# A change to a kernel

A Trainium2 kernel in raw Bass. Each change is traced through the code before it is run; then its result is given, and at the end why.

## The kernel

This version passes the check below. Parts that the changes do not touch are left out, as marked.

~~~python
import math
from contextlib import ExitStack
from itertools import product
import numpy as np
import concourse.bass as bass
from concourse import mybir
F32 = mybir.dt.float32
F32R = mybir.dt.float32r
BF16 = mybir.dt.bfloat16
ALU = mybir.AluOpType
ACT = mybir.ActivationFunctionType
AX = mybir.AxisListType
P = 128
B, S, D = 32, 64, 256
NT = B * S // P
DC = D // P
H, DH = 16, 16
NP = H // 2
SLOTS = 2
# ... lines 20 to 22 left out
DCX = 64
FF = 1024
ROUND = 1.5 * 2.0 ** 23
LOWEST = -(2.0 - 2.0 ** -7) * 2.0 ** 127
LEAD = 2
class Steps:
    def __init__(self, engine, sem):
        self.engine, self.sem, self.base, self.n = engine, sem, 0, 0
# ... lines 31 to 40 left out
def rounds(engine, first, order, start=lambda r: None):
# ... lines 42 to 54 left out
def staggered(engine, first, body, start=lambda r: None):
    def at(r, g, ahead):
        return r + (g + ahead) // SLOTS, (g + ahead) % SLOTS
    for stage, tile in first:
        stage(*at(0, 0, tile))
    peel = -(-max(ahead for _, ahead in body) // SLOTS)
    with engine.Fori(0, ROUNDS - peel) as r:
        start(r)
        for g in range(SLOTS):
            for stage, ahead in body:
                stage(*at(r, g, ahead))
    start(ROUNDS - peel)
    for r in range(ROUNDS - peel, ROUNDS):
        for g in range(SLOTS):
# ... lines 69 to 75 stand in the diff
    stats = [sb(f"{name}_stats{g}", [P, 6]) for g in G]
    mv = [sb(f"{name}_mv{g}", [P, 3]) for g in G]
    rstd = [sb(f"{name}_rstd{g}", [P, 1]) for g in G]
    xn = [sb(f"{name}_xn{g}", [P, D]) for g in G]
    xnT = [sb(f"{name}_xnT{g}", [P, DC, P]) for g in G]
    qT = [sb(f"{name}_qT{g}", [P, DC, P]) for g in G]
    kbd = [sb(f"{name}_kbd{g}", [P, DC, 4, P]) for g in G]
    vbd = [sb(f"{name}_vbd{g}", [P, 2, NP, 2 * DH]) for g in G]
    prob = [sb(f"{name}_prob{g}", [P, H, S]) for g in G]
# ... lines 85 to 88 left out
    front = [pb(f"{name}_front{g}", [P, 512]) for g in G]
# ... lines 90 to 93 left out
    if kind == "bias":
        added = sb(f"{name}_added", [P, D])
        bk4 = sb(f"{name}_bk4", [P, DC, 4])
# ... lines 97 to 106 left out
    s_qk = sem("attention_qk_made")
# ... lines 108 to 119 left out
    s_y = sem("attention_out_made")
    s_x = sem("attention_x_updated")
    s_zero = sem("attention_zeros_set")
    s_bo = sem("attention_bias_made")
# ... lines 124 to 129 stand in the diff
    def is_first(r):
        return isinstance(r, int) and r == 0
    def upto(r, g):
        return r * SLOTS + before + g + 1
# ... lines 134 to 145 stand in the diff
                        pool.wait_ge(s_qk, two_before(r, g))
                        pool.wait_ge(s_v, two_before(r, g))
                        pool.tensor_copy(ctxT[g][:, :], w["ctx"][:, bass.ds((r * SLOTS + g) * P, P)])\
                            .then_inc(s_ctx, 1)
                    pool.wait_ge(s_var, upto(r, g))
                    pool.tensor_tensor(rstd[g][:, :], mv[g][:, 1:2], const["minus_half"][:, 0:1], ALU.pow)\
                        .then_inc(s_rstd, 1)
# ... lines 153 to 158 stand in the diff
            if nth == 0:
                pe.sem_inc(s_qk, LEAD)
                pe.sem_inc(s_v, LEAD)
            def turn_x(r, g):
                pe.wait_ge(s_xn, upto(r, g))
                if not is_first(r):
                    pe.wait_ge(s_kbd, upto(r - 1, g))
                for c in range(DC):
                    last = pe.transpose(front[g][:, c * P:(c + 1) * P], xn[g][:, c * P:(c + 1) * P], ident[:, :])
                last.then_inc(s_xT, 1)
            def bank_free(r, g):
                if not (isinstance(r, int) and r * SLOTS + g < 3):
                    pe.wait_ge(s_x, two_before(r, g) - 1)
            def project_qk(r, g):
                if kind != "rope":
                    bank_free(r, g)
                pe.wait_ge(s_xTc, upto(r, g))
# ... lines 176 to 184 left out
                else:
                    pe.wait_ge(s_ctx, upto(r, g))
# ... lines 187 to 193 left out
                last.then_inc(s_qk, 1)
# ... lines 195 to 208 left out
            def turn_qk(r, g):
                bank_free(r, g)
                pe.wait_ge(s_qkc, r * SLOTS + g + 1)
                for c in range(2 * DC):
                    last = pe.transpose(front[g][:, c * P:(c + 1) * P], qk[g][:, c * P:(c + 1) * P], ident[:, :])
                last.then_inc(s_qkT, 1)
            def scores(r, g):
                pe.wait_ge(s_kbd, upto(r, g))
                for u in range(2):
                    pe.matmul(score[g][:, u, :], identb[:, :], maskb[:, :].unsqueeze(1).broadcast_to([P, 8, S]),
                              start=True, stop=False, skip_group_check=True)
                for c in range(DC):
                    for u in range(2):
                        rows = slice(S * u, S * u + S)
# ... lines 223 to 227 left out
            def turn_probs(r, g):
                pe.wait_ge(s_exp, upto(r, g))
# ... lines 230 to 233 left out
            def values(r, g):
                pe.wait_ge(s_pTc, upto(r, g))
# ... lines 236 to 246 left out
            def out(r, g):
                last_tile = isinstance(r, int) and r * SLOTS + g == NT - 1
                pe.wait_ge(s_on, upto(r, g))
                pe.wait_ge(s_vc, upto(r, g) if last_tile else upto(r, g) + 1)
                for c in range(DC):
# ... lines 252 to 258 stand in the diff
                                     start=(c == 0), stop=(c == DC - 1))
                last.then_inc(s_bo, 1)
                pe.wait_ge(s_boc, 1)
            if kind == "rope":
                staggered(pe, ((turn_x, 0), (turn_x, 1), (project_qk, 0), (project_qk, 1), (turn_qk, 0), (turn_qk, 1),
# ... lines 264 to 273 left out
        def _(act):
            def keep_xT(r, g):
                act.wait_ge(s_xT, upto(r, g))
                act.copy(xnT[g][:, :, :], front[g][:, 0:D]).then_inc(s_xTc, 1)
            def keep_v(r, g):
                act.wait_ge(s_v, LEAD + upto(r, g))
                if is_first(r):
                    act.wait_ge(s_zero, SLOTS * (nth + 1))
# ... lines 282 to 284 left out
            def keep_qk(r, g):
                if kind == "rope":
                    act.wait_ge(s_qkT, r * SLOTS + g + 1)
                else:
                    act.wait_ge(s_qk, LEAD + upto(r, g))
# ... lines 290 to 302 stand in the diff
                    for i in range(4):
                        last = act.activation(kbd[g][:, :, i, :], kT, ACT.Identity, scale=head4[:, i:i + 1])
                last.then_inc(s_kbd, 1)
            def exps(r, g):
                act.wait_ge(s_shift, upto(r, g))
                act.activation(prob[g][:, :, :], prob[g][:, :, :], ACT.Exp, scale=DH ** -0.5).then_inc(s_exp, 1)
            def keep_probT(r, g):
# ... lines 310 to 319 stand in the diff
                          ((keep_probT, 0), (keep_xT, 2), (exps, 1), (keep_qk, 2), (keep_v, 2)))
        @block.vector
        def _(dve):
# ... lines 323 to 334 stand in the diff
                step.done(dve.bn_aggr(mv[g][:, 0:2], stats[g][:, :]))
                dve.tensor_scalar(mv[g][:, 1:2], mv[g][:, 1:2], EPS, None, ALU.add).then_inc(s_var, 1)
            def normalise(r, g):
                x = x_all[:, bass.ds(r * SLOTS + g, 1), :]
                dve.wait_ge(s_rstd, upto(r, g))
                if not is_first(r):
                    dve.wait_ge(s_xT, upto(r - 1, g))
# ... lines 342 to 347 stand in the diff
                sn = w["sin"][:, :].rearrange("p (n e) -> p n e", e=2)
                dve.tensor_tensor(t1[g][:, :], front[g][:, :], w["cos"][:, :], ALU.mult)
                dve.tensor_tensor(t2p[:, :, 0], fp[:, :, 1], sn[:, :, 0], ALU.mult)
                step.done(dve.tensor_tensor(t2p[:, :, 1], fp[:, :, 0], sn[:, :, 1], ALU.mult))
                dve.tensor_tensor(qk[g][:, :], t1[g][:, :], t2[g][:, :], ALU.add).then_inc(s_qkc, 1)
            def shift(r, g):
                dve.wait_ge(s_sc, upto(r, g))
# ... lines 355 to 358 left out
            def scale_heads(r, g):
                dve.wait_ge(s_o, upto(r, g))
                step.done(dve.reciprocal(rden[g][:, :], score[g][:, 0, D:2 * D]))
                dve.tensor_tensor(headsT[g][:, :, :], score[g][:, 0, 0:D].rearrange("p (c t) -> p c t", c=DC),
                                  rden[g][:, :].rearrange("p (c t) -> p c t", c=DC), ALU.mult).then_inc(s_on, 1)
            def update_x(r, g):
                dve.wait_ge(s_y, upto(r, g))
                if kind == "bias":
                    dve.wait_ge(s_xb, r * SLOTS + g + 1)
                x = x_all[:, bass.ds(r * SLOTS + g, 1), :].rearrange("p a (b d) -> p (a b) d", b=2)
                dve.tensor_tensor(x, vps[1 - g][:, :, P:D], x, ALU.add).then_inc(s_x, 1)
            def start(r):
                step.start(r * SLOTS * tile_steps + steps_before + steps_ahead)
            step.start(steps_before)
            if kind == "rope":
# ... lines 374 to 379 stand in the diff
                                (shift, 0), (gather, 3)),
                          ((shift, 1), (normalise, 3), (scale_heads, 0), (gather, 4), (update_x, 0)),
                          start)
    return steps_before + NT * tile_steps
CH, CK, CQ = 16, 128, 192
HALF = CQ // 2
CP = CH // 2
QW = CP * S
SKP = 1608
KQ = SKP // 4
NKT = -(-SK // P)
# ... lines 391 to 394 left out
def context_weights(sb, prep_sb, sem, a):
    kept = (sb("cx_wbig", [P, DC, CP, 2 * CQ]), sb("cx_mw", [P, CP, 2, 3, DCX]), sb("cx_wvo", [P, CP, D]))
    tables = (sb("cx_tab", [P, 2, 3, S]), sb("cx_kcos", [P, NKT, DCX]), sb("cx_ksin", [P, NKT, DCX]))
# ... lines 398 to 400 left out
    arrived = {kind: (sem(f"cx_{kind}_loaded"), 32) for kind in ("big", "rotated", "values")}
    arrived["tables"] = (sem("cx_tables_loaded"), 48)
    raw = {key: prep_sb(f"cx_{key}", shape) for key, shape in shapes.items()}
    pairs = [(raw[key][tuple(slice(None) for _ in shape)], a[f"cx_{key}"], arrived[kinds[key]][0])
# ... lines 405 to 409 left out
def absorbing_jobs(raw, wbig, mw, wvo):
    wq, wkcq, wqrT, wkrT, wkckv, woT = (raw[key] for key in ("wq", "wkcq", "wqrT", "wkrT", "wkckv", "woT"))
    def big(pe, o, n):
        j, c = divmod(n, DC)
        for e in range(2):
            last = pe.matmul(o[:, e * CQ:(e + 1) * CQ], wq[:, 2 * j + e, c * P:(c + 1) * P],
                             wkcq[:, 2 * j + e, :], start=True, stop=True)
        return last
    def rotated(pe, o, j):
        wide = [(0, 0, slice(0, P), slice(0, P)), (1, 2, slice(0, P), slice(0, P))]
        narrow = [(0, 1, slice(0, 64), slice(P, CQ)), (1, 1, slice(64, P), slice(P, CQ))]
        for pieces in (wide, narrow) if j % 2 == 0 else (narrow, wide):
            for cs, (e, tile, rows, cols) in product(range(2), pieces):
                at = (cs * 3 + tile) * DCX
                last = pe.matmul(o[rows, at:at + DCX], wqrT[:, 2 * j + e, cs, cols], wkrT[:, 2 * j + e, :],
                                 start=True, stop=True)
        return last
    def values(pe, o, j):
        for e in range(2):
            last = pe.matmul(o[DCX * e:DCX * e + DCX, 0:D], wkckv[:, 2 * j + e, :], woT[:, 2 * j + e, :],
                             start=True, stop=True)
        return last
    jobs = [(big, n, wbig[:, n % DC, n // DC, :], 2 * CQ, "big") for n in range(CP * DC)]
# ... lines 433 to 439 stand in the diff
    kr = sb("cx_kr", [P, NKT, DCX])
    khl = sb("cx_khl", [P, NKT, 2, DCX])
    kp = [sb(f"cx_kp{i}", [P, SKT], F32R) for i in range(2)]
# ... lines 443 to 450 left out
    rstd = sb("cx_rstd", [P, 1])
    xn = sb("cx_xn", [P, D])
    xnT = sb("cx_xnT", [P, DC, P])
# ... lines 454 to 460 stand in the diff
    mhalf = sb("cx_mhalf", [P, PIECES // 2, 2])
    nmax = sb("cx_nmax", [P, PIECES // 2])
    nmh = sb("cx_nmh", [P, PIECES // 2], BF16)
# ... lines 464 to 507 left out
    s_x = sem("cx_x_updated")
# ... lines 509 to 541 left out
    def is_first(n):
        return isinstance(n, int) and n == 0
    with nc.Block() as block:
        @block.sync
        def _(sp):
            def fetch(n):
                sp.dma_start(ctx[:, :, :], a["cx_ctxN"][bass.ds(n, 1), :, :, :]).then_inc(s_ctx, 16)
                sp.dma_start(ctxr[:, :, :], a["cx_ctxrN"][bass.ds(n, 1), :, :, :]).then_inc(s_ctx, 16)
            def move(n, e):
                sp.wait_ge(s_kp, KROUNDS * (n + 1))
                if not isinstance(n, int) or n >= 2:
                    sp.wait_ge(s_st, (n - 1) * 2 * NKT)
                sp.dma_start(k1[e][:, :].bitcast(F32), kp[e][:, 0:SKP].bitcast(F32)).then_inc(s_kd[e], 16)
                sp.dma_start(k2[e][0:DCX, :].bitcast(F32), kp[e][0:DCX, 0:SKP].bitcast(F32)).then_inc(s_kd[e], 16)
            def before():
                fetch(0)
                sp.wait_ge(s_kr, 1)
                fetch(1)
                sp.wait_ge(s_set, 6)
                move(0, 0)
                sp.wait_ge(s_kr, 2)
                fetch(2)
            def batch(n, t, e, more, next, far):
                if next:
                    move(n + 1, 1 - e)
                if far:
                    sp.wait_ge(s_kr, n + 3)
                    fetch(n + 3)
            batches(sp, before, batch)
        @block.gpsimd
        def _(pool):
            def rotate(n, part):
# ... lines 574 to 576 left out
                else:
                    pool.tensor_tensor(ctxr[:, :, :], ctxr[:, :, :], ksin[:, :, :], ALU.mult).then_inc(s_rope, 1)
            def sum_keys(n):
# ... lines 580 to 582 left out
                pool.tensor_tensor(kr[:, :, :], ctx[:, :, :], ctxr[:, :, :], ALU.add).then_inc(s_kr, 1)
# ... lines 584 to 586 left out
            def root(t):
                pool.wait_ge(s_var, t + 1)
                pool.tensor_tensor(rstd[:, :], mv[:, 1:2], const["minus_half"][:, 0:1], ALU.pow).then_inc(s_rstd, 1)
            def add(n, kt):
# ... lines 591 to 597 left out
                pool.tensor_tensor(acc[rows, :, :], sofar, prob[slot(kt)][rows, :, :], ALU.add).then_inc(s_acc, 1)
# ... lines 599 to 632 left out
        def _(pe):
# ... lines 634 to 756 left out
            def batch(n, t, e, more, next, far):
                for kt in range(NKT):
# ... lines 759 to 784 left out
                    if 0 <= kt - TURN_AT < KROUNDS and more:
                        if kt == TURN_AT and not is_first(n):
                            if e == 0:
                                pe.wait_ge(s_x, t)
# ... lines 789 to 795 left out
        def _(act):
# ... lines 797 to 830 left out
            def exps(n, kt):
                rows = slice(0, nk(kt))
                for p in range(2):
# ... lines 834 to 843 left out
                    act.activation(prob[slot(kt)][rows, p, :], st[p][rows, :], ACT.Exp).then_inc(s_exp, 1)
# ... lines 845 to 893 left out
        def _(dve):
            step = Steps(dve, s_dve)
            def gather(t, base):
# ... lines 897 to 901 left out
                dve.tensor_scalar(mv[:, 1:2], mv[:, 1:2], EPS, None, ALU.add).then_inc(s_var, 1)
            def normalise(t):
# ... lines 904 to 907 left out
                dve.tensor_scalar(xn[:, :], x, mv[:, 0:1], rstd[:, 0:1], ALU.subtract, ALU.mult).then_inc(s_xn, 1)
# ... lines 909 to 944 left out
            def scale_heads(n, e):
                dve.wait_ge(s_rcp, 2 * n + 2)
                dve.wait_ge(s_avk, n + 1)
                dve.tensor_tensor(heads[:, :, e, :], summed[:, :, :], misc[:, :].rearrange("p (j s) -> p j s", s=S),
                                  ALU.mult).then_inc(s_hd, 1)
            def update_x(t):
                dve.wait_ge(s_out, t + 1)
                x = x_all[:, bass.ds(t, 1), :]
                dve.tensor_tensor(x, misc[:, 0:D].unsqueeze(1), x, ALU.add).then_inc(s_x, 1)
            def before():
# ... lines 955 to 957 left out
                dve.tensor_copy(identb[:, :], ident[:, :]).then_inc(s_one, 1)
# ... lines 959 to 1001 left out
def context_layout(inp, a, rows, spread):
# ... lines 1003 to 1018 left out
    tab = np.stack([cos.T, sin.T], axis=0)
# ... lines 1020 to 1022 left out
    sin = sin * np.where(np.arange(DCX) < DCX // 2, -1.0, 1.0).astype(f)
    at = np.minimum(np.arange(SKT), SK - 1)
    def tiles(m):
        return np.moveaxis(m[..., at, :].reshape(m.shape[:-2] + (NKT, P, DCX)), -2, -3)
# ... lines 1027 to 1033 stand in the diff
    w1T = sb("f0_w1T", [P, DC, FF], BF16)
    w2T = sb("f0_w2T", [P, FC, D], BF16)
    s1row = sb("f0_s1row", [P, FF])
    s2row = sb("f0_s2row", [P, D])
    bias = sb("f0_round", [P, 2])
    with ExitStack() as prep:
        def psb(nm, shape, dt=F32):
# ... lines 1041 to 1048 stand in the diff
        q2 = psb("f0_q2", [P, DC, FF], BF16)
        diag = psb("f0_diag", [P, FC + DC, P])
        ones = psb("f0_ones", [P, P])
        w1ps = ppb("f0_w1ps", [P, DC, FF], BF16)
# ... lines 1053 to 1059 stand in the diff
        s_clip = sem("f0_w_clipped")
        s_q = sem("f0_w_quantised")
        s_diag = sem("f0_w_diagonals")
        s_ps = sem("f0_w_turned")
        s_rows = sem("f0_scale_rows")
        s_kept = sem("f0_w_kept")
        order = ((w2, q2, FC, DC, FF), (w1, q1, 0, FC, D))
# ... lines 1067 to 1074 stand in the diff
            def _(dve):
                step = Steps(dve, s_step)
                dve.memset(ones[:, :], 1.0)
                dve.memset(bias[:, 0:1], ROUND)
                dve.memset(bias[:, 1:2], -ROUND)
                for m, (w, q, lo, n, width) in enumerate(order):
                    sc, rc = asum[:, lo:lo + n], rec[:, lo:lo + n]
                    dve.wait_ge(s_load[m], 16)
                    step.done(dve.tensor_reduce(sc, w[:, :, :], AX.X, ALU.add, apply_absolute_value=True))
                    step.done(dve.tensor_scalar(sc, sc, 1.0 / width, 1e-5, ALU.mult, ALU.max))
                    dve.reciprocal(rc, sc).then_inc(s_scale, 1)
                for m, (w, q, lo, n, width) in enumerate(order):
                    for i in range(n):
                        last = dve.tensor_scalar(diag[:, lo + i, :], ident[:, :], asum[:, lo + i:lo + i + 1], None,
                                                 ALU.mult)
                    last.then_inc(s_diag, 1)
                    dve.wait_ge(s_scaled, m + 1)
                    dve.tensor_scalar(w[:, :, :], w[:, :, :], ROUND + 1.0, ROUND - 1.0, ALU.min, ALU.max)\
                        .then_inc(s_clip, 1)
                dve.wait_ge(s_ps, 1)
                dve.tensor_copy(w2T[:, :, :], w2ps[:, :, :])
                dve.wait_ge(s_rows, 1)
                dve.tensor_copy(s2row[:, :], s2ps[:, :])
                dve.wait_ge(s_ps, 2)
                dve.tensor_copy(w1T[:, 0, :], w1ps[:, 0, :]).then_inc(s_kept, 1)
            @block.scalar
            def _(act):
                for m, (w, q, lo, n, width) in enumerate(order):
                    act.wait_ge(s_scale, m + 1)
                    for i in range(n):
                        last = act.activation(w[:, i, :], w[:, i, :], ACT.Identity, bias=bias[:, 0:1],
                                              scale=rec[:, lo + i:lo + i + 1])
                    last.then_inc(s_scaled, 1)
                    act.wait_ge(s_clip, m + 1)
                    act.activation(q[:, :, :], w[:, :, :], ACT.Identity, bias=bias[:, 1:2]).then_inc(s_q, 1)
                act.wait_ge(s_rows, 2)
                act.copy(s1row[:, :], s1ps[:, :])
                act.wait_ge(s_ps, 2)
                act.copy(w1T[:, 1, :], w1ps[:, 1, :]).then_inc(s_kept, 1)
            @block.tensor
            def _(pe):
                pe.wait_ge(s_diag, 1)
                for i in range(DC):
                    last = pe.matmul(s2ps[:, i * P:(i + 1) * P], ones[:, :], diag[:, FC + i, :], start=True, stop=True)
                last.then_inc(s_rows, 1)
                pe.wait_ge(s_q, 1)
                for i in range(FC):
                    for c in range(DC):
                        last = pe.transpose(w2ps[:, i, c * P:(c + 1) * P], q2[:, c, i * P:(i + 1) * P], identb[:, :])
                last.then_inc(s_ps, 1)
                pe.wait_ge(s_diag, 2)
                for i in range(FC):
                    last = pe.matmul(s1ps[:, i * P:(i + 1) * P], ones[:, :], diag[:, i, :], start=True, stop=True)
                last.then_inc(s_rows, 1)
                pe.wait_ge(s_q, 2)
                for i in range(FC):
                    for c in range(DC):
                        last = pe.transpose(w1ps[:, c, i * P:(i + 1) * P], q1[:, i, c * P:(c + 1) * P], identb[:, :])
                last.then_inc(s_ps, 1)
    stats = [sb(f"f0_stats{g}", [P, 6]) for g in G]
    mv = [sb(f"f0_mv{g}", [P, 3]) for g in G]
    rstd = [sb(f"f0_rstd{g}", [P, 1]) for g in G]
    xn = [sb(f"f0_xn{g}", [P, D]) for g in G]
    amax = [sb(f"f0_amax{g}", [P, 2]) for g in G]
    inv = [sb(f"f0_inv{g}", [P, 2]) for g in G]
# ... lines 1140 to 1147 stand in the diff
    up = [pb(f"f0_up{g}", [P, FF]) for g in G]
    turned = [pb(f"f0_turned{g}", [P, FC, P], BF16) for g in G]
    down = pb("f0_down", [P, SLOTS, D])
    made = pb("cx_made", [P, 512])
# ... lines 1152 to 1166 left out
    s_x = sem("f0_x_updated")
# ... lines 1168 to 1174 left out
    with nc.Block() as block:
        @block.sync
        def _(sp):
            sp.wait_ge(*arrived["tables"])
        @block.gpsimd
        def _(pool):
            def root(t):
                pool.wait_ge(s_var, t + 1)
                pool.tensor_tensor(rstd[t % 2][:, :], mv[t % 2][:, 1:2], const["minus_half"][:, 0:1], ALU.pow)\
                    .then_inc(s_rstd, 1)
            def update_x(t):
                pool.wait_ge(s_ch, t + 1)
                x = x_all[:, t, :]
                pool.tensor_tensor(x, x, change[t % 2][:, :], ALU.add).then_inc(s_x, 1)
            for t in range(3):
                root(t)
            for t in range(NT):
                if t > 0:
                    update_x(t - 1)
                if t + 3 < NT:
                    root(t + 3)
            update_x(NT - 1)
        @block.tensor
        def _(pe):
# ... lines 1199 to 1227 left out
            def make(n):
                product, j, _, _, kind = jobs[n]
                pe.wait_ge(*arrived[kind])
# ... lines 1231 to 1247 left out
        def _(act):
# ... lines 1249 to 1251 left out
            def gelu(t):
                act.wait_ge(s_hid, t + 1)
                act.activation(hid[t % 2][:, :], hid[t % 2][:, :], ACT.Gelu_apprx_tanh).then_inc(s_gelu, 1)
            def round_hidden(t):
# ... lines 1256 to 1258 left out
                act.activation(scaled[t % 2][:, :], hid[t % 2][:, :], ACT.Identity, bias=bias[:, 0:1],
                               scale=inv[t % 2][:, 1:2]).then_inc(s_scd, 1)
# ... lines 1261 to 1265 left out
            def keep(n):
                _, _, kept, w, _ = jobs[n]
                act.wait_ge(s_made, n + 1)
                act.copy(kept, made[:, 0:w]).then_inc(s_keep, 1)
# ... lines 1270 to 1284 left out
        def _(dve):
# ... lines 1286 to 1291 left out
            def gather(t):
# ... lines 1293 to 1295 left out
                dve.tensor_scalar(mv[t % 2][:, 1:2], mv[t % 2][:, 1:2], EPS, None, ALU.add).then_inc(s_var, 1)
# ... lines 1297 to 1307 left out
            def unscale(t):
# ... lines 1309 to 1311 left out
                dve.scalar_tensor_tensor(out=hid[t % 2][:, :], in0=up[t % 2][:, :], scalar=back[t % 2][:, 0:1],
                                         in1=s1row[:, :], op0=ALU.mult, op1=ALU.mult).then_inc(s_hid, 1)
# ... lines 1314 to 1324 left out
            def change_x(t):
                dve.wait_ge(s_down, t + 1)
                if t >= 2:
                    dve.wait_ge(s_x, t - 1)
                dve.scalar_tensor_tensor(out=change[t % 2][:, :], in0=down[:, t % 2, :], scalar=back[t % 2][:, 1:2],
                                         in1=s2row[:, :], op0=ALU.mult, op1=ALU.mult).then_inc(s_ch, 1)
# ... lines 1331 to 1354 left out
GW = GT * P
CE = E + 1
PARTS = 3
def experts_weights(sb, a):
# ... lines 1359 to 1361 left out
    before = sb("moe_before", [P, E, E])
    owner = sb("moe_owner", [P, NFC, P])
    pairs = [(wr[:, :, :], a["moe_wr"]), (before[:, :, :], a["moe_before"])]
# ... lines 1365 to 1368 left out
def experts_mlp(nc, sb, pb, sem, x_all, const, out, wgu, wd, wr, before, owner):
    ident, identb = const["ident"], const["identb"]
# ... lines 1371 to 1387 left out
    RING = 3
# ... lines 1389 to 1394 left out
    front = pb("moe_front", [P, GW])
# ... lines 1396 to 1416 left out
    s_x = sem("moe_x_updated")
# ... lines 1418 to 1434 left out
    with nc.Block() as block:
        @block.sync
        def _(sp):
            for g in range(NG):
                sp.wait_ge(s_x, (g + 1) * GT)
                sp.dma_start(out[g * GW:(g + 1) * GW, :].rearrange("(t p) d -> p t d", p=P),
                             x_all[:, g * GT:(g + 1) * GT, :]).then_inc(s_out, 16)
            sp.wait_ge(s_out, 16 * NG)
        @block.gpsimd
        def _(pool):
            for g in range(NG):
                for half in range(2):
                    tiles = slice(2 * half, 2 * half + 2)
                    pool.wait_ge(s_var, 2 * g + half + 1)
                    pool.tensor_tensor(rstd[:, tiles], mv[:, tiles, 1],
                                       const["minus_half"][:, 0:1].broadcast_to([P, 2]), ALU.pow).then_inc(s_rstd, 1)
        @block.tensor
        def _(pe):
# ... lines 1453 to 1503 left out
            def down_product(g, k):
                n = chunk(g, k)
                pe.wait_ge(s_hid, n + 1)
                if k == 0 and g > 0:
                    pe.wait_ge(s_x, g * GT)
# ... lines 1509 to 1541 left out
        def _(act):
            def keep_xT(g, half):
# ... lines 1544 to 1551 left out
            def router_exp(g):
# ... lines 1553 to 1556 left out
                act.activation(rw[:, :, E:CE], logit[:, :, E:CE], ACT.Exp, scale=-1.0).then_inc(s_rx, 1)
            def keep_coefficients(g):
# ... lines 1559 to 1561 left out
                act.copy(coefT[g % 2][:, :], front[:, :]).then_inc(s_cTc, 1)
            def silus(g, k):
                n = chunk(g, k)
                act.wait_ge(s_gate, n + 1)
                if n >= RING:
                    act.wait_ge(s_gated, n - RING + 1)
                act.activation(silu[n % RING][:, :], gate[n % 2][:, :], ACT.Silu).then_inc(s_silu, 1)
# ... lines 1569 to 1584 left out
        def _(dve):
# ... lines 1586 to 1588 left out
            def gather(g, half):
# ... lines 1590 to 1596 left out
                tiles = mv[:, 2 * half:2 * half + 2, 1]
                dve.tensor_scalar(tiles, tiles, EPS, None, ALU.add).then_inc(s_var, 1)
            def normalise(g, half):
# ... lines 1600 to 1602 left out
                for i in (2 * half, 2 * half + 1):
                    dve.tensor_scalar(xn[:, i, :], x_all[:, g * GT + i, :], mv[:, i, 0:1], rstd[:, i:i + 1],
                                      ALU.subtract, ALU.mult).then_inc(s_xn, 1)
# ... lines 1606 to 1637 left out
            def gated_product(g, k):
# ... lines 1639 to 1643 left out
                dve.tensor_tensor(gated[n % 2][:, :], silu[n % RING][:, :], share[:, :], ALU.mult).then_inc(s_gated, 1)
            def hidden(g, k):
# ... lines 1646 to 1648 left out
                if n >= RING:
                    dve.wait_ge(s_down, n - RING + 1)
                dve.tensor_tensor(hidT[n % RING][:, :], gated[n % 2][:, :], up[n % 2][:, :], ALU.mult)\
                    .then_inc(s_hid, 1)
            def update_x(g):
                dve.wait_ge(s_down, chunk(g, NFC))
                for i in range(GT):
                    x = x_all[:, g * GT + i, :]
                    dve.tensor_tensor(x, acc[:, i, :], x, ALU.add).then_inc(s_x, 1)
# ... lines 1658 to 1684 left out
def more_layout(inp, a, rows, spread):
# ... lines 1686 to 1696 left out
    a["moe_wgu"] = np.stack(wgu).reshape(2, NFC, P, DC, P).transpose(4, 1, 0, 3, 2)
    wd = np.concatenate([inp["L1_ffn_w2"].transpose(0, 2, 1).reshape(E * FE, D), inp["L1_ffn_shared_down_w"].T,
                         np.zeros((NFC * P - NF, D), f)], axis=0)
    a["moe_wd"] = wd.reshape(NFC, P, D).transpose(1, 0, 2)
# ... lines 1701 to 1719 stand in the diff
        def _(sp):
            sp.wait_ge(sem_loaded, 16 * len(pairs))
def attention_weights(sb, a, phase, kind):
    shapes = {"o": [P, DC, D]}
    if kind == "context":
        shapes |= {"q": [P, DC, D], "k": [DCX, D], "v": [DCX, 2, P], "ctx": [DCX, B * S]}
    else:
        shapes |= {"qk": [P, DC, 2 * D], "v": [P, DC, 2, P]}
    if kind == "bias":
        shapes |= {"bq": [P, DC], "bk": [P, DC], "bv": [P, DC], "bo": [P, D]}
    if kind == "rope":
        shapes |= {"cos": [P, 2 * D], "sin": [P, 2 * D]}
    w = {key: sb(f"{phase}_w{key}", shape) for key, shape in shapes.items()}
    return w, [(w[key][tuple(slice(None) for _ in shape)], a[f"{phase}_{key}"]) for key, shape in shapes.items()]
def perceiver(nc, a, out):
    with ExitStack() as whole:
        semaphores = {}
        def sem(name):
            if name not in semaphores:
                semaphores[name] = whole.enter_context(nc.semaphore(name))
            return semaphores[name]
        def holder(stack):
            def sb(name, shape, dt=F32):
                return stack.enter_context(nc.sbuf_tensor(name, shape, dt))
            def pb(name, shape, dt=F32):
                return stack.enter_context(nc.psum_tensor(name, shape, dt))
            return sb, pb
        sb, _ = holder(whole)
        x_all = sb("x_all", [P, NT, D])
        const = {
            "ident": sb("ident", [P, P]),
            "mask": sb("mask", [P, S]),
            "head4": sb("head4", [P, 4]),
# ... lines 1753 to 1791 stand in the diff
    f = np.float32
    def rows(m):
        n, k = m.shape
# ... lines 1795 to 1814 left out
    for ph, src in (("a1", "L0_attn"), ("a2", "L1_attn")):
# ... lines 1816 to 1840 left out
~~~

## The check

Each version is built for the chip and then run in the instruction-level simulator with its race detector on. The run must end, and the outputs must be finite and agree with the reference within bounds. A version can fail by a data race, a semaphore race, a deadlock, NaN or inf, wrong values, a read of memory that it has not written, or a refusal by the build. The simulator fills memory that was never written with NaN and refuses most reads of bytes that still belong to an earlier tile. The race detector takes semaphore waits and drains, with what follows from them, as order. Queue order serves between TensorE's matmuls and transposes, except in the row-tile case below; on another engine it does not order a compute instruction's write after an earlier compute instruction's read, whatever the distance. It also counts as data races, when nothing orders them, two engines on one PSUM bank and 32-partition quadrant, reads included; two matmuls from different row tiles of one tiling mode into one bank and quadrant; and two Pool instructions in which different Q7 cores both read or both write the same 16 partitions, the cores being counted from each operand's start partition. A wait on an engine's compute instruction covers its earlier compute instructions. Most reads of SBUF or PSUM bytes last written under another tensor's name are refused, padding included.

## Change 1, to the kernel above

~~~diff
--- before.py
+++ after.py
@@ -69,7 +69,7 @@
             for stage, ahead in body:
                 if r * SLOTS + g + ahead < NT:
                     stage(*at(r, g, ahead))
-def small_attention(nc, sb, pb, sem, kind, name, w, x_all, const, nth, steps_before):
+def small_attention(nc, sb, pb, sem, kind, name, w, x_all, const, nth, steps_before, loaded, later=()):
     ident, identb, maskb, head4, onesbd = (const[k] for k in ("ident", "identb", "maskb", "head4", "onesbd"))
     G = range(SLOTS)
     before = nth * NT
@@ -124,6 +124,8 @@
     s_boc = sem("attention_bias_kept")
     s_xb = sem("attention_bias_added")
     s_dve = sem("attention_dve_step")
+    s_kbd2 = sem("attention_second_k_spread")
+    s_x_loaded = [sem("x_front_loaded"), sem("x_rest_loaded")]
     F = 3 if kind == "rope" else 2
     tile_steps = 5 if kind == "rope" else 4
     steps_ahead = 2 * (F + 2) + (F if kind == "rope" else 0) + 1
@@ -134,12 +136,16 @@
     def two_before(r, g):
         return LEAD + r * SLOTS + before + g - 1
     with nc.Block() as block:
+        @block.sync
+        def _(sp):
+            for dst, src, arrived in later:
+                sp.dma_start(dst, src).then_inc(arrived, 16)
         @block.gpsimd
         def _(pool):
             for g in G:
                 pool.memset(vbd[g][:, :, :, :], 0.0).then_inc(s_zero, 1)
-            if kind == "bias":
-                pool.wait_ge(s_boc, 1)
+            if kind == "context":
+                pool.wait_ge(*loaded)
             with pool.Fori(0, ROUNDS) as r:
                 for g in G:
                     if kind == "context":
@@ -153,6 +159,7 @@
                     if kind == "bias":
                         x = x_all[:, bass.ds(r * SLOTS + g, 1), :]
                         pool.wait_ge(s_xn, upto(r, g))
+                        pool.wait_ge(s_boc, 1)
                         pool.tensor_tensor(x, x, added[:, :].unsqueeze(1), ALU.add).then_inc(s_xb, 1)
         @block.tensor
         def _(pe):
@@ -252,7 +259,9 @@
                     last = pe.matmul(vps[1 - g][:, :, P:D], headsT[g][:, c, :], w["o"][:, c, :],
                                      start=(c == 0), stop=(c == DC - 1))
                 last.then_inc(s_y, 1)
-            pe.wait_ge(s_zero, SLOTS * (nth + 1))
+            if kind != "bias":
+                pe.wait_ge(s_zero, SLOTS * (nth + 1))
+            pe.wait_ge(*loaded)
             if kind == "bias":
                 for c in range(DC):
                     last = pe.matmul(front[0][:, 0:D], w["bv"][:, c:c + 1].broadcast_to([P, P]), w["o"][:, c, :],
@@ -290,13 +299,13 @@
                 if kind == "bias":
                     if is_first(r) and g == 0:
                         act.wait_ge(s_boc, 1)
+                    act.wait_ge(s_kbd2, r * SLOTS + g + 1)
                     for c in range(DC):
                         act.activation(qT[g][:, c, :], front[g][:, c * P:(c + 1) * P], ACT.Identity,
                                        bias=w["bq"][:, c:c + 1])
-                    for c in range(DC):
-                        for i in range(4):
-                            last = act.activation(kbd[g][:, c, i, :], front[g][:, D + c * P:D + (c + 1) * P],
-                                                  ACT.Identity, bias=bk4[:, c, i:i + 1], scale=head4[:, i:i + 1])
+                    for i in range(4):
+                        last = act.activation(kbd[g][:, 0, i, :], front[g][:, D:D + P], ACT.Identity,
+                                              bias=bk4[:, 0, i:i + 1], scale=head4[:, i:i + 1])
                 else:
                     act.copy(qT[g][:, :, :], front[g][:, 0:D])
                     kT = front[g][:, D:2 * D].rearrange("p (c t) -> p c t", c=DC)
@@ -310,10 +319,16 @@
                 act.wait_ge(s_pT, upto(r, g))
                 act.copy(probT[g][:, 0:4, :], score[g][:, 0, :])
                 act.copy(probT[g][:, 4:8, :], score[g][:, 1, :]).then_inc(s_pTc, 1)
+            if kind == "bias":
+                act.wait_ge(*loaded)
             if kind == "rope":
                 staggered(act, ((keep_xT, 0), (keep_xT, 1), (keep_qk, 0), (keep_qk, 1), (keep_v, 0), (keep_v, 1),
                                 (keep_xT, 2), (exps, 0)),
                           ((keep_probT, 0), (keep_xT, 3), (exps, 1), (keep_qk, 2), (keep_v, 2)))
+            elif kind == "bias":
+                staggered(act, ((keep_xT, 0), (keep_xT, 1), (keep_v, 0), (keep_qk, 0), (keep_v, 1), (keep_qk, 1),
+                                (exps, 0)),
+                          ((keep_probT, 0), (keep_xT, 2), (exps, 1), (keep_v, 2), (keep_qk, 2)))
             else:
                 staggered(act, ((keep_xT, 0), (keep_xT, 1), (keep_qk, 0), (keep_v, 0), (keep_qk, 1), (keep_v, 1),
                                 (exps, 0)),
@@ -323,12 +338,21 @@
             step = Steps(dve, s_dve)
             if nth == 0:
                 dve.sem_inc(s_x, LEAD)
-            if kind == "bias":
+            def make_biases(r, g):
+                dve.wait_ge(*loaded)
                 dve.tensor_tensor(bk4[:, :, :], w["bk"][:, :].unsqueeze(2).broadcast_to([P, DC, 4]),
                                   head4[:, :].unsqueeze(1).broadcast_to([P, DC, 4]), ALU.mult)
                 dve.wait_ge(s_bo, 1)
                 dve.tensor_tensor(added[:, :], front[0][:, 0:D], w["bo"][:, :], ALU.add).then_inc(s_boc, 1)
+            def spread_k(r, g):
+                dve.wait_ge(s_qk, LEAD + upto(r, g))
+                for i in range(4):
+                    last = dve.tensor_scalar(kbd[g][:, 1, i, :], front[g][:, D + P:D + 2 * P], w["bk"][:, 1:2],
+                                             head4[:, i:i + 1], ALU.add, ALU.mult)
+                last.then_inc(s_kbd2, 1)
             def gather(r, g):
+                if nth == 0:
+                    dve.wait_ge(s_x_loaded[0 if is_first(r) else 1], 16)
                 x = x_all[:, bass.ds(r * SLOTS + g, 1), :]
                 step.done(dve.bn_stats(stats[g][:, :], x))
                 dve.memset(mv[0][:, 2:3], 0.0)
@@ -342,6 +366,8 @@
                 dve.tensor_scalar(xn[g][:, :], x, mv[g][:, 0:1], rstd[g][:, 0:1], ALU.subtract, ALU.mult)\
                     .then_inc(s_xn, 1)
             def turn(r, g):
+                if is_first(r) and g == 0:
+                    dve.wait_ge(*loaded)
                 dve.wait_ge(s_qk, LEAD + upto(r, g))
                 t2p = t2[g][:, :].rearrange("p (n e) -> p n e", e=2)
                 fp = front[g][:, :].rearrange("p (n e) -> p n e", e=2)
@@ -374,6 +400,11 @@
                 staggered(dve, ((gather, 0), (gather, 1), (normalise, 0), (normalise, 1), (gather, 2), (normalise, 2),
                                 (turn, 0), (turn, 1), (turn, 2), (gather, 3), (normalise, 3), (shift, 0), (gather, 4)),
                           ((shift, 1), (normalise, 4), (scale_heads, 0), (turn, 3), (gather, 5), (update_x, 0)),
+                          start)
+            elif kind == "bias":
+                staggered(dve, ((gather, 0), (gather, 1), (make_biases, 0), (normalise, 0), (normalise, 1), (gather, 2),
+                                (normalise, 2), (spread_k, 0), (spread_k, 1), (shift, 0), (gather, 3)),
+                          ((shift, 1), (normalise, 3), (scale_heads, 0), (spread_k, 2), (gather, 4), (update_x, 0)),
                           start)
             else:
                 staggered(dve, ((gather, 0), (gather, 1), (normalise, 0), (normalise, 1), (gather, 2), (normalise, 2),
@@ -433,7 +464,7 @@
     jobs += [(rotated, j, mw[:, j, :, :, :], 6 * DCX, "rotated") for j in range(CP)]
     jobs += [(values, j, wvo[:, j, :], D, "values") for j in range(CP)]
     return jobs
-def context_attention(nc, sb, pb, sem, a, x_all, const, wbig, mw, wvo, tab, kcos, ksin):
+def context_attention(nc, sb, pb, sem, a, x_all, const, room, wbig, mw, wvo, tab, kcos, ksin):
     ident = const["ident"]
     ctx = sb("cx_ctx", [P, NKT, DCX])
     ctxr = sb("cx_ctxr", [P, NKT, DCX])
@@ -454,7 +485,7 @@
     TURNS = 4
     turn = [sb(f"cx_turn{i}", [P, 2, 3, 2, S]) for i in range(TURNS)]
     RING = 4
-    prob = [sb(f"cx_prob{i}", [P, 2, QW]) for i in range(RING + 1)]
+    prob = [place.rearrange("p (u q) -> p u q", u=2) for place in room] + [sb("cx_prob4", [P, 2, QW])]
     acc = sb("cx_acc", [P, 2, QW])
     ones = sb("cx_ones", [P, DCX])
     identb = sb("cx_identb", [P, P], BF16)
@@ -1027,7 +1058,7 @@
     a["cx_kcos"], a["cx_ksin"] = tiles(cos), tiles(sin)
     a["cx_ctxN"] = tiles(inp["ctx_512"])
     a["cx_ctxrN"] = tiles(np.roll(inp["ctx_512"], DCX // 2, axis=2))
-def quantised_mlp(nc, sb, pb, sem, a, x_all, const, later, jobs, arrived):
+def quantised_mlp(nc, sb, pb, sem, w1, w2, s_load, x_all, const, later, jobs, arrived):
     ident, identb = const["ident"], const["identb"]
     G = range(SLOTS)
     FC = FF // P
@@ -1041,8 +1072,6 @@
             return prep.enter_context(nc.sbuf_tensor(nm, shape, dt))
         def ppb(nm, shape, dt=F32):
             return prep.enter_context(nc.psum_tensor(nm, shape, dt))
-        w1 = psb("f0_w1", [P, FC, D])
-        w2 = psb("f0_w2", [P, DC, FF])
         asum = psb("f0_asum", [P, FC + DC])
         rec = psb("f0_rec", [P, FC + DC])
         q1 = psb("f0_q1", [P, FC, D], BF16)
@@ -1053,7 +1082,6 @@
         w2ps = ppb("f0_w2ps", [P, FC, D], BF16)
         s1ps = ppb("f0_s1ps", [P, FF])
         s2ps = ppb("f0_s2ps", [P, D])
-        s_load = [sem("f0_w2_loaded"), sem("f0_w1_loaded")]
         s_step = sem("f0_prep_step")
         s_scale = sem("f0_w_scales")
         s_scaled = sem("f0_w_scaled")
@@ -1067,8 +1095,6 @@
         with nc.Block() as block:
             @block.sync
             def _(sp):
-                sp.dma_start(w2[:, :, :], a["f0_w2"]).then_inc(s_load[0], 16)
-                sp.dma_start(w1[:, :, :], a["f0_w1"]).then_inc(s_load[1], 16)
                 for dst, src, loaded in later:
                     sp.dma_start(dst, src).then_inc(loaded, 16)
             @block.vector
@@ -1140,8 +1166,8 @@
     back = [sb(f"f0_back{g}", [P, 2]) for g in G]
     y1 = [sb(f"f0_y1{g}", [P, D], BF16) for g in G]
     y1T = [sb(f"f0_y1T{g}", [P, DC, P], BF16) for g in G]
-    hid = [sb(f"f0_hid{g}", [P, FF]) for g in G]
-    scaled = [sb(f"f0_scaled{g}", [P, FF]) for g in G]
+    hid = [w1[:, 4 * g:4 * g + 4, :].rearrange("p i d -> p (i d)") for g in G]
+    scaled = [w2[:, g, :] for g in G]
     y2 = [sb(f"f0_y2{g}", [P, FF], BF16) for g in G]
     y2T = [sb(f"f0_y2T{g}", [P, FC, P], BF16) for g in G]
     change = [sb(f"f0_change{g}", [P, D]) for g in G]
@@ -1701,19 +1727,6 @@
     owner = np.minimum(np.arange(NFC * P) // FE, E)[None, :] == np.arange(CE)[:, None]
     owner = np.concatenate([np.tile(owner, (PARTS, 1)), np.zeros((P - PARTS * CE, NFC * P), bool)], axis=0)
     a["moe_owner"] = owner.astype(f).reshape(P, NFC, P)
-def load(nc, sem_loaded, pairs, sem_later=None, later=()):
-    with nc.Block() as block:
-        @block.sync
-        def _(sp):
-            for dst, src in pairs[0::2]:
-                sp.dma_start(dst, src).then_inc(sem_loaded, 16)
-            for dst, src in later:
-                sp.dma_start(dst, src).then_inc(sem_later, 16)
-            sp.wait_ge(sem_loaded, 16 * len(pairs))
-        @block.scalar
-        def _(act):
-            for dst, src in pairs[1::2]:
-                act.dma_start(dst, src).then_inc(sem_loaded, 16)
 def await_load(nc, sem_loaded, pairs):
     with nc.Block() as block:
         @block.sync
@@ -1753,39 +1766,68 @@
             "onesbd": sb("onesbd", [P, 2 * DH]),
             "minus_half": sb("minus_half", [P, 1]),
         }
-        pairs = [(x_all[:, :, :], a["x"].rearrange("(t p) d -> p t d", p=P))]
-        pairs += [(const[k][:, :], a[k]) for k in const]
-        load(nc, sem("s_const_loaded"), pairs)
-        const |= {"identb": sb("identb", [P, P], BF16), "maskb": sb("maskb", [P, S], BF16)}
-        with nc.Block() as block:
-            @block.vector
-            def _(dve):
-                dve.tensor_copy(const["identb"][:, :], const["ident"][:, :])
-                dve.tensor_copy(const["maskb"][:, :], const["mask"][:, :]).then_inc(sem("s_const_cast"), 1)
+        casts = {"identb": sb("identb", [P, P], BF16), "maskb": sb("maskb", [P, S], BF16)}
+        tiles = a["x"].rearrange("(t p) d -> p t d", p=P)
+        s_x, s_const = [sem("x_front_loaded"), sem("x_rest_loaded")], sem("s_const_loaded")
+        s_a0, s_a1, s_a2 = sem("s_a0_loaded"), sem("s_a1_loaded"), sem("s_a2_loaded")
+        w2, a2_pairs = attention_weights(sb, a, "a2", "rope")
+        a2_pairs = [(dst, src, s_a2) for dst, src in a2_pairs]
+        f0_w1, f0_w2 = sb("f0_w1", [P, FF // P, D]), sb("f0_w2", [P, DC, FF])
+        f0_loaded = [sem("f0_w2_loaded"), sem("f0_w1_loaded")]
+        f0_pairs = [(f0_w2[:, :, :], a["f0_w2"], f0_loaded[0]), (f0_w1[:, :, :], a["f0_w1"], f0_loaded[1])]
         steps = 0
-        for nth, (phase, kind) in enumerate((("a0", "context"), ("a1", "bias"))):
+        with ExitStack() as early:
+            w0, pairs0 = attention_weights(holder(early)[0], a, "a0", "context")
+            w1, pairs1 = attention_weights(holder(early)[0], a, "a1", "bias")
+            with nc.Block() as block:
+                @block.sync
+                def _(sp):
+                    sp.dma_start(x_all[:, 0:4, :], tiles[:, 0:4, :]).then_inc(s_x[0], 16)
+                    for dst, src in pairs0[0::2]:
+                        sp.dma_start(dst, src).then_inc(s_a0, 16)
+                    sp.dma_start(x_all[:, 4:NT, :], tiles[:, 4:NT, :]).then_inc(s_x[1], 16)
+                    for dst, src in pairs1:
+                        sp.dma_start(dst, src).then_inc(s_a1, 16)
+                    sp.wait_ge(s_const, 16 * len(const))
+                @block.scalar
+                def _(act):
+                    for k in const:
+                        act.dma_start(const[k][:, :], a[k]).then_inc(s_const, 16)
+                    for dst, src in pairs0[1::2]:
+                        act.dma_start(dst, src).then_inc(s_a0, 16)
+                @block.vector
+                def _(dve):
+                    dve.wait_ge(s_const, 16 * len(const))
+                    dve.tensor_copy(casts["identb"][:, :], const["ident"][:, :])
+                    dve.tensor_copy(casts["maskb"][:, :], const["mask"][:, :]).then_inc(sem("s_const_cast"), 1)
+            const |= casts
             with ExitStack() as stack:
                 sb, pb = holder(stack)
-                w, pairs = attention_weights(sb, a, phase, kind)
-                load(nc, sem(f"s_{phase}_loaded"), pairs)
-                steps = small_attention(nc, sb, pb, sem, kind, phase, w, x_all, const, nth, steps)
+                steps = small_attention(nc, sb, pb, sem, "context", "a0", w0, x_all, const, 0, steps,
+                                        (s_a0, 16 * len(pairs0)))
+            with ExitStack() as stack:
+                sb, pb = holder(stack)
+                steps = small_attention(nc, sb, pb, sem, "bias", "a1", w1, x_all, const, 1, steps,
+                                        (s_a1, 16 * len(pairs1)), f0_pairs)
         with ExitStack() as later_stack, ExitStack() as prep:
             later_sb, later_pb = holder(later_stack)
             kept, tables, raw, later, arrived = context_weights(later_sb, holder(prep)[0], sem, a)
             with ExitStack() as stack:
                 sb, pb = holder(stack)
-                quantised_mlp(nc, sb, pb, sem, a, x_all, const, later, absorbing_jobs(raw, *kept), arrived)
+                quantised_mlp(nc, sb, pb, sem, f0_w1, f0_w2, f0_loaded, x_all, const, later + a2_pairs,
+                              absorbing_jobs(raw, *kept), arrived)
             prep.close()
-            context_attention(nc, later_sb, later_pb, sem, a, x_all, const, *kept, *tables)
+            room = [f0_w1[:, 4 * i:4 * i + 4, :].rearrange("p i d -> p (i d)") for i in range(2)]
+            room += [f0_w2[:, i, :] for i in range(2)]
+            context_attention(nc, later_sb, later_pb, sem, a, x_all, const, room, *kept, *tables)
         with ExitStack() as later_stack:
             later_sb, later_pb = holder(later_stack)
             kept, later_pairs = experts_weights(later_sb, a)
             sem_later = sem("s_moe_loaded")
             with ExitStack() as stack:
                 sb, pb = holder(stack)
-                w, pairs = attention_weights(sb, a, "a2", "rope")
-                load(nc, sem("s_a2_loaded"), pairs, sem_later, later_pairs)
-                small_attention(nc, sb, pb, sem, "rope", "a2", w, x_all, const, 2, steps)
+                small_attention(nc, sb, pb, sem, "rope", "a2", w2, x_all, const, 2, steps,
+                                (s_a2, 16 * len(a2_pairs)), [(dst, src, sem_later) for dst, src in later_pairs])
             await_load(nc, sem_later, later_pairs)
             experts_mlp(nc, later_sb, later_pb, sem, x_all, const, out, *kept)
 def _layout(inp):
~~~

### Trace

1. The hunks in order.
- `small_attention` gains `loaded` and `later`, the semaphores `s_kbd2` and `s_x_loaded`, and a sync block that issues `later`.
- Pool waits on `loaded` for context only, and its `s_boc` wait moves beside the `added` sum.
- PE drops the `s_zero` wait for bias and waits on `loaded`.
- In bias, `kbd[g][:, 1]` moves from ACT to a DVE `spread_k`, `keep_v` moves ahead of `keep_qk`, and `make_biases` moves after two gathers.
- `gather` waits for x, and `turn` waits for `loaded`.
- `prob` slots 0 to 3 become views of `f0_w1` and `f0_w2`; `hid` and `scaled` become views of the same two tensors.
- `load` goes, and `perceiver` loads early, with a0 and a1 weights in `early` and a2 and f0 tensors living throughout.

2. Does the first block load everything it must? ACT issues the constants on `s_const`; SP and DVE both wait for `16 * len(const)`, and DVE casts after that wait. Later blocks follow the block's end. `const |= casts` comes after the block, so the count covers only the loaded keys. `s_a0` collects five DMAs from two queues, and the only threshold is their full total, so no partial count can satisfy it.

3. Can a gather read x too early? `x_all[:, 0:4, :]` signals `s_x[0]`, tiles 4 to 15 signal `s_x[1]`. Prefix gathers 0 and 1 have r = 0 and wait on the front. Gather 2 is `at(0, 0, 2)` = (1, 0), so it waits on the rest; DVE has by then passed both waits, which covers tiles 2 and 3. Loop trips wait on the rest again. `update_x(0)` writes tile 0 after that. Closed by `dve.wait_ge(s_x_loaded[0 if is_first(r) else 1], 16)`.

4. Who reads weights without a wait? In a0, PE waits on `loaded` before its products and Pool before copying `w["ctx"]`. In a1, PE waits before using `bv`, ACT waits before `bq`, and DVE waits in `make_biases` before `bk` and `bo`; `spread_k` follows on that same engine. In a2, PE waits, and DVE waits at the first `turn`, before `cos` and `sin`. Each printed reader has its wait.

5. Is the removed `s_zero` wait on PE needed in a1? PE reads `vbd` in `values`, after `pe.wait_ge(s_pTc, ...)`. That comes from ACT's `keep_probT`, and ACT earlier ran `keep_v(0)` with `act.wait_ge(s_zero, SLOTS * (nth + 1))`, which is 4. Pool's two memsets in each of a0 and a1 make 4. The order still arrives through ACT.

6. Bias startup as a cycle hunt. DVE runs gathers 0 and 1, then waits for `s_bo`. PE waits only on `loaded`, runs its product into `front[0]`, increments `s_bo`, and waits for `s_boc`; DVE supplies it. Pool meanwhile makes rstd(0) and waits for xn(0). DVE normalises 0, Pool passes `s_boc`, adds, and makes rstd(1); DVE normalises 1. No cycle. Pool's read of `added` follows its own `s_boc` wait, and its write of x follows `s_xn`.

7. `spread_k` and PSUM. `front[g]` is 512 fp32, one bank, so DVE and ACT must not both read it unordered. For tile 0, DVE waits for `s_qk`, performs four reads, and the last increments `s_kbd2` to 1. ACT waits `s_kbd2 >= r * SLOTS + g + 1`, also 1, before its first `qT` read. Tile 5 (r = 2, g = 1) asks for 6, and tile 15 asks for 16. The next `turn_x` into the bank waits for `s_kbd`, incremented by ACT after both. The bank never has two unordered users.

8. Could DVE overwrite `kbd[g][:, 1]` while PE still reads it for tile n-2? At `spread_k(2)` DVE has already run `shift(0)`, which waits on `s_sc` for tile 0. In the body, `shift(1)` precedes `spread_k(2)`, so `spread_k(3)` is also covered. Forward, `scores` waits for `s_kbd`, which follows ACT's wait on `s_kbd2`. Closed both ways.

9. Values: DVE gives (k + bk) * head4; ACT gives k * head4 + bk4, with bk4 = bk * head4. These agree. Both pointer scalars are fp32, so they have the same dtype, as the Trainium skill requires of two `[P, 1]` scalars in one Vector instruction, and only one tensor comes from PSUM. The output goes to SBUF.

10. Do the new stage orders stall? Bias prefix steps remain four gathers of two plus one shift, 9, matching `steps_ahead` = 2 * 4 + 1. ACT now takes `keep_v(0)` before `keep_qk(0)`; that stalls only if PE needs `kbd(0)` before projecting v(0). The PE order for this kind is left out (lines 264 to 273), so this stays a small unseen risk. In the body, `spread_k(2)` needs `project_qk(2)`, which needs xT(2); xn(2) is made in the prefix. `bank_free` for tile 3 needs update 0, done one body pass earlier.

11. Views. `f0_w1` is [P, 8, 256]; four rows flatten to 1024, the size of `hid`, and `f0_w2[:, g, :]` is also 1024. The prep block ends before either view is written. `room` gives four such strips, each split to [P, 2, 512], and QW = 8 * 64 = 512; with `cx_prob4` that makes RING + 1 = 5. Writes and reads use one tensor name, and rows are limited by `nk(kt)`. The f0 block ends before attention writes there.

12. The new f0 DMAs write tensors with their own storage during a1, and prep waits on `s_load[0]` for w2 and `s_load[1]` for w1, matching `order`. The a2 weights also sit in lasting storage. Expert loads now run in the a2 block and meet `await_load`.

13. Space in the f0 main phase, bytes per partition. Lasting: x 16384, constants about 1300, a2 12288, f0 16384, about 46360. Context kept tensors with 13 key tiles: 53248. Raw tensors, shaped from their uses: 77824. f0 tensors: w1T, w2T, rows and bias 13320; working tiles about 14700. Sum about 205450. The Trainium skill gives about 208 KiB usable, 212992, so some 7 KiB remain. Prep comes to about 204650. The raw shapes are inferred, and the expert phase, which grows 28672, cannot be totalled because NFC is not printed.

14. Forecast: no printed line yields a fault. The riskiest new access is DVE's read of `front[g]` beside ACT, closed by `act.wait_ge(s_kbd2, r * SLOTS + g + 1)`. What remains is space in the phases not totalled, the expert phase among them, and the unseen PE order. A pass is expected.

Verdict before the run: it passes the check (chance of passing: 81 in 100).

### Result

The version passed the check. It also gave the right result on a Trainium2 chip.

## Why change 1 passed

A near version failed with a data race:

~~~text
PsumBankConflict: PSUM bank conflict (core 0): Activation READ(a1_front0) and the earlier DVE READ(a1_front0) both use PSUM bank 0, partitions 0-31, and nothing orders them: the earlier instruction is DVE instruction #183 and engine Activation is only synchronized with DVE instructions through #174.
[cut]
~~~

From that version to this one:

~~~diff
--- before.py
+++ after.py
@@ -171,6 +171,4 @@
                 if not is_first(r):
                     pe.wait_ge(s_kbd, upto(r - 1, g))
-                    if kind == "bias":
-                        pe.wait_ge(s_kbd2, r * SLOTS + g - 1)
                 for c in range(DC):
                     last = pe.transpose(front[g][:, c * P:(c + 1) * P], xn[g][:, c * P:(c + 1) * P], ident[:, :])
@@ -224,6 +222,4 @@
             def scores(r, g):
                 pe.wait_ge(s_kbd, upto(r, g))
-                if kind == "bias":
-                    pe.wait_ge(s_kbd2, r * SLOTS + g + 1)
                 for u in range(2):
                     pe.matmul(score[g][:, u, :], identb[:, :], maskb[:, :].unsqueeze(1).broadcast_to([P, 8, S]),
@@ -304,4 +300,5 @@
                     if is_first(r) and g == 0:
                         act.wait_ge(s_boc, 1)
+                    act.wait_ge(s_kbd2, r * SLOTS + g + 1)
                     for c in range(DC):
                         act.activation(qT[g][:, c, :], front[g][:, c * P:(c + 1) * P], ACT.Identity,
@@ -329,4 +326,8 @@
                                 (keep_xT, 2), (exps, 0)),
                           ((keep_probT, 0), (keep_xT, 3), (exps, 1), (keep_qk, 2), (keep_v, 2)))
+            elif kind == "bias":
+                staggered(act, ((keep_xT, 0), (keep_xT, 1), (keep_v, 0), (keep_qk, 0), (keep_v, 1), (keep_qk, 1),
+                                (exps, 0)),
+                          ((keep_probT, 0), (keep_xT, 2), (exps, 1), (keep_v, 2), (keep_qk, 2)))
             else:
                 staggered(act, ((keep_xT, 0), (keep_xT, 1), (keep_qk, 0), (keep_v, 0), (keep_qk, 1), (keep_v, 1),
~~~

The easiest place to break is `front[g]`: it is `[P, 512]` fp32, one PSUM bank, and after the change two engines read it. DVE's `spread_k` reads the second key chunk while ACT's `keep_qk` reads the query chunks and the first key chunk. Both are released by `s_qk`, so that semaphore does not order them.

`act.wait_ge(s_kbd2, r * SLOTS + g + 1)` stands before ACT's first `qT` read, and the last of the four DVE reads increments `s_kbd2`. Tile 0 waits for 1, tile 15 for 16.

The near version placed its `s_kbd2` waits on PE, in `turn_x` and `scores`. Those protect reuse of the bank and the reading of `kbd`, but leave ACT unordered with DVE: the message names Activation and DVE reads of `a1_front0`, ACT synchronized only through DVE instruction #174, the read being #183. With the wait on ACT, `s_kbd` is incremented after `s_kbd2` is met, so the existing PE waits on `s_kbd` cover DVE too.

The deciding rule, two engines on one bank and quadrant with reads included, is in the check's description. The PSUM page of the Trainium skill measures ScalarE-read against VectorE-read colliding on trn2, mostly with wrong data. The near version on a chip: not run.

The trace in hindsight. Step 7 decided it: it ran the DVE and ACT reads of `front[g]` against `s_kbd2`, and the near version fails exactly there. Rechecked: 4 zero increments, 9 prefix steps, `s_kbd2` targets 1, 6 and 16, 1024-element strips, 28672 bytes of growth and about 205450 bytes in the f0 phase.

Step 10 rested on the unprinted PE order, and step 13 on inferred raw shapes and an expert phase that could not be totalled. The pass settles both for this version: it builds, fits and does not deadlock. The chip result is separate evidence that the run there ends with right values.

To carry over. When a change splits the reading of one PSUM bank and quadrant between ACT and DVE, check that something orders one engine's read after the other's, by a wait between the two as here or by a chain through another engine; a wait on PE for both, or a common producer semaphore, does not by itself order the two reads.
